# Batched token attention with convolutional ELU projections, then routed gated units

A Trainium2 kernel in raw Bass, and a series of changes to it. Each change is traced through the code, then its result is given.

The attention part is a software pipeline over 8 batches: iteration `it` prepares Q, K and V of batch `it + 1`, computes scores and row maxima of batch `it`, and finishes the exponentials, the V products and the outputs of the batches in flight. PE makes transposes and matmuls, DVE reduces maxima and combines ELU terms, ACT takes exponentials and copies out of PSUM, Pool and ACT split values into bfloat16 parts, and SP moves the parts through DRAM scratch into `q_rep` and `k_rep`. PSUM holds `ps_max` (four banks), `ps_st` (two), `ps_pv` and `ps_misc` (one each); iteration -1 has no scores, so its small products borrow other banks through `misc`. All order between engines comes from counting semaphores, and on PE the `tenants` table names the reader that must finish before a borrowed bank is written again. The gated units then read the normalised outputs from `hall`.

## The inputs

The reference program's inputs, by name, type and shape:

~~~text
x: float32 [8, 750, 128]
L0_tok_WQ: float32 [3, 128, 128]
L0_tok_WK: float32 [3, 128, 128]
L0_tok_WV: float32 [3, 128, 128]
L0_tok_BQ: float32 [128]
L0_tok_BK: float32 [128]
L0_tok_BV: float32 [128]
L0_attn_expand: float32 [128, 544]
L0_attn_project: float32 [256, 128]
L0_attn_position_bias_mult: float32 []
L0_ffn_router_w: float32 [64, 128]
L0_ffn_w1: float32 [512, 128]
L0_ffn_b1: float32 [512]
L0_ffn_w2: float32 [128, 512]
L0_ffn_b2: float32 [128]
~~~

## The kernel

This version passes the check below. Parts that the changes do not touch are left out, as marked.

~~~python
from contextlib import ExitStack
import concourse.bass as bass
from concourse import mybir
F32 = mybir.dt.float32
BF16 = mybir.dt.bfloat16
U32 = mybir.dt.uint32
ALU = mybir.AluOpType
ACT = mybir.ActivationFunctionType
AX = mybir.AxisListType
P = 128
B, LX = 8, 750
TAPS = 3
L = LX - TAPS + 1
NT = -(-L // P)
LP = NT * P
REST = L - (NT - 1) * P
XREST = LX - (NT - 1) * P
HALF = L // 2
NH, DH = 8, 16
GH = 4
NG = NH // GH
KS = 6 * DH
KM = KS + 2
STEPS = NG * 2 * NT
LAG = 16
RING = 12
def rows(t):
    return P if t < NT - 1 else REST
def token_attention(nc, ctx, hall, x, wq, wk, wv, bq, bk, bv):
    def sb(name, shape, dt):
        return ctx.enter_context(nc.sbuf_tensor(name, shape, dt))
    def psum(name, shape, dt):
        return ctx.enter_context(nc.psum_tensor(name, shape, dt))
    def sem(name):
        return ctx.enter_context(nc.semaphore(name))
# ... lines 36 to 46 left out
    parts = {n: sb("parts_" + n, [P, 3, LP], BF16) for n in "qk"}
    q_rep = sb("q_rep", [KM, 2, NH, LP], BF16)
    k_rep = sb("k_rep", [KM, 2, NH, LP], BF16)
    v_z = sb("v_z", [P, 4 * P], F32)
    v_exp = sb("v_exp", [P, 4 * P], F32)
    v_neg = sb("v_neg", [P, 4 * P], F32)
    v_hat = sb("v_hat", [P, 2, NT * NH, 32], F32)
    probs = sb("probs", [P, RING, HALF], F32)
    out_T = sb("out_T", [P, NG, LP], F32)
    inv_sum = sb("inv_sum", [P, 2, 4 * GH], F32)
    neg_max = sb("neg_max", [P, NH * NT], F32)
    max_parts = sb("max_parts", [P, P], BF16)
    max_T = sb("max_T", [2 * GH * NT, P], BF16)
    ps_max = psum("ps_max", [P, 2, 2, 512], F32)
    ps_st = psum("ps_st", [P, 2, 512], F32)
    ps_pv = psum("ps_pv", [P, 512], F32)
    ps_misc = psum("ps_misc", [P, 512], F32)
    scratch = {n: nc.dram_tensor("scratch_" + n, (3, DH, NH, LP), BF16, kind="Internal").ap() for n in "qk"}
    loaded = sem("a_loaded")
    ident_set = sem("a_ident_set")
    ones_set = sem("a_ones_set")
    padded = sem("a_padded")
    x_loaded = sem("a_x_loaded")
# ... lines 70 to 73 left out
    qk_neg = sem("a_qk_neg")
    qk_elu = sem("a_qk_elu")
    part_1 = sem("a_part_1")
    qk_resid = sem("a_qk_resid")
    part_2 = sem("a_part_2")
    qk_split = sem("a_qk_split")
    ident_steps = sem("a_ident_steps")
    scr_done = sem("a_scr_done")
    rep_done = [sem(f"a_rep_done{g}") for g in range(NG)]
    sc_full = sem("b_sc_full")
    sc_max = sem("b_sc_max")
# ... lines 85 to 87 left out
    mx_copied = sem("b_mx_copied")
    mx_rows = [sem(f"b_mx_rows{g}") for g in range(NG)]
    v_full = sem("b_v_full")
    v_biased = sem("b_v_biased")
    v_exped = sem("b_v_exped")
    v_negd = sem("b_v_negd")
    v_ready = sem("b_v_ready")
    st_full = sem("c_st_full")
    p_ready = sem("c_p_ready")
    pv_done = sem("c_pv_done")
    pv_copied = sem("c_pv_copied")
    o_turned = sem("c_o_turned")
    o_inv = sem("c_o_inv")
    o_done = sem("c_o_done")
    block = ctx.enter_context(nc.Block())
    PADDED = 7
    LOOP0, LOOPS = 1, 3
    def run(eng, body):
        for it in (-1, 0):
            body(it, it % 2, (True, it >= 0, False))
        with eng.Fori(0, LOOPS) as r:
            for u in range(2):
                body(r * 2 + (LOOP0 + u), (LOOP0 + u) % 2, (True, True, True))
        for it in (B - 1, B):
            body(it, it % 2, (False, it < B, True))
    def probs_step(it, s, stages):
        _, b, b1 = stages
        if s < LAG:
            return (it - 1, s + STEPS - LAG) if b1 else None
        return (it, s - LAG) if b and s < STEPS else None
    def first_of(it):
        return isinstance(it, int) and it < 0
    def misc(it, task):
        return ps_max[:, task % 4 // 2, task % 2, :] if first_of(it) else ps_misc
    def wait_apart(eng, sem, value):
        if not isinstance(value, int):
            value = eng.to_reg(value)
            eng.wait_ge(loaded, 16 * 6)
        eng.wait_ge(sem, value)
    @block.sync
    def _(sp):
        sp.dma_start(x_in[:, 0:NT - 1, :], x[0, 0:(NT - 1) * P, :].rearrange("(t p) c -> p t c", p=P)).then_inc(x_loaded, 16)
        sp.dma_start(x_in[0:XREST, NT - 1, :], x[0, (NT - 1) * P:LX, :]).then_inc(x_loaded, 16)
        for n, w in (("q", wq), ("k", wk), ("v", wv)):
            sp.dma_start(w_sb[n][:, :, :], w.rearrange("t i o -> i t o")).then_inc(loaded, 16)
        for n, b in (("q", bq), ("k", bk)):
            sp.dma_start(b_col[n][:, :], b.rearrange("(c o) -> c o", o=1)).then_inc(loaded, 16)
        sp.dma_start(bv_row[:, :], bass.AP(tensor=bv.tensor, offset=0, ap=[[0, P], [1, P]])).then_inc(loaded, 16)
        def replicate(odd, g):
            gs = slice(GH * g, GH * g + GH)
            for n, rep in (("q", q_rep), ("k", k_rep)):
                for r0, n_terms in ((0, 3), (3 * DH, 2), (5 * DH, 1)):
                    part = {0: 0, 3 * DH: 1, 5 * DH: 2}[r0] if n == "q" else 0
                    step = 0 if n == "q" else DH * NH * LP
                    src = bass.AP(tensor=scratch[n].tensor, offset=part * DH * NH * LP + GH * g * LP,
                                  ap=[[step, n_terms], [NH * LP, DH], [1, GH * LP]])
                    sp.dma_start(rep[r0:r0 + n_terms * DH, odd, gs, :], src).then_inc(rep_done[g], 16)
        def maxima_rows(it, odd, g):
            wait_apart(sp, mx_copied, it * NG + g + 1)
            for j in range(2):
                sp.dma_start(q_rep[KS + j:KS + j + 1, odd, GH * g:GH * g + GH, :],
                             max_T[j * GH * NT:(j + 1) * GH * NT, :]).then_inc(mx_rows[g], 16)
        def body(it, odd, stages):
            a, b, b1 = stages
            nxt = 1 - odd
            if a and not (isinstance(it, int) and it < 0):
                wait_apart(sp, x_turned, (it + 1) * 2)
                sp.dma_start(x_in[:, 0:NT - 1, :],
                             x[bass.ds(it + 1, 1), 0:(NT - 1) * P, :].rearrange("b (t p) c -> p (b t) c", p=P)).then_inc(x_loaded, 16)
                sp.dma_start(x_in[0:XREST, NT - 1, :],
                             x[bass.ds(it + 1, 1), (NT - 1) * P:LX, :].rearrange("b p c -> p (b c)")).then_inc(x_loaded, 16)
            if b:
                if b1:
                    wait_apart(sp, o_done, it * 4)
                replicate(odd, 1)
            if b1:
                maxima_rows(it - 1, nxt, 1)
            if a:
                wait_apart(sp, qk_split, (it + 1) * 4 + 4)
                if not isinstance(it, int) or it >= 0:
                    wait_apart(sp, rep_done[1], (it + 1) * 96)
                else:
                    sp.wait_ge(padded, PADDED)
                for n in "qk":
                    for j in range(3):
                        sp.dma_start(scratch[n][j].rearrange("d h l -> h d l"), parts[n][:, j, :]).then_inc(scr_done, 16)
                if b:
                    maxima_rows(it, odd, 0)
                wait_apart(sp, scr_done, (it + 1) * 96 + 96)
                if b1:
                    wait_apart(sp, p_ready, (it - 1) * 96 + 48)
                replicate(nxt, 0)
            elif b:
                maxima_rows(it, odd, 0)
        run(sp, body)
    @block.gpsimd
    def _(pool):
        pool.memset(ident[:, :], 0.0).then_inc(ident_steps, 1)
        pool.wait_ge(ident_steps, 1)
        pool.affine_select(out=ident[:, :], in_=ident[:, :], compare_op=ALU.not_equal, fill=1.0, base=0,
                           pattern=[[-1, P]], channel_multiplier=1).then_inc(ident_steps, 1)
        pool.wait_ge(ident_steps, 2)
        pool.tensor_copy(ident_bf[:, :], ident[:, :]).then_inc(ident_set, 1)
        pool.wait_ge(ident_set, 1)
        def body(it, odd, stages):
            a, b, b1 = stages
            if a:
                for i in range(4):
                    n, hh = "qk"[i // 2], i % 2
                    cols = slice(HALF * hh, HALF * hh + HALF)
                    k = (it + 1) * 4 + i + 1
                    wait_apart(pool, part_1, k)
                    pool.tensor_tensor(resid[:, i % 2, :], elu_out[:, i % 2, :], parts[n][:, 0, cols], ALU.subtract).then_inc(qk_resid, 1)
                    wait_apart(pool, part_2, k)
                    pool.tensor_tensor(parts[n][:, 2, cols], resid[:, i % 2, :], parts[n][:, 1, cols], ALU.subtract).then_inc(qk_split, 1)
                for r, nt in ((0, 4), (1, 2)):
                    wait_apart(pool, v_exped, (it + 1) * 2 + r + 1)
                    if r or not first_of(it):
                        wait_apart(pool, v_ready, (it + 1) * 2 + r)
                    pool.tensor_scalar(v_neg[:, 0:nt * P], v_exp[:, 0:nt * P], 1.0, -1.0, ALU.min, ALU.add).then_inc(v_negd, 1)
            if first_of(it):
                pool.wait_ge(v_negd, 2)
                pool.memset(k_rep[KS:KM, :, :, :], 1.0).then_inc(ones_set, 1)
                pool.wait_ge(ones_set, 1)
        run(pool, body)
    @block.scalar
    def _(act):
        act.wait_ge(loaded, 16 * 6)
        def body(it, odd, stages):
            a, b, b1 = stages
            nxt = 1 - odd
            def before(s):
                if a and s in (2, 3):
                    r = s - 2
                    lo, hi = (0, 4 * P) if r == 0 else (4 * P, LX)
                    act.wait_ge(x_turned, (it + 1) * 2 + r + 1)
                    act.copy(xT[:, nxt, lo:hi], misc(it, r)[:, 0:hi - lo]).then_inc(xT_ready, 1)
                if a and s in (4, 6, 8, 10):
                    i = (s - 4) // 2
                    act.wait_ge(qk_full, (it + 1) * 4 + i + 1)
                    if i >= 2 or not first_of(it):
                        act.wait_ge(qk_neg, (it + 1) * 4 + i - 1)
                    act.activation(elu_exp[:, i % 2, :], misc(it, 2 + i)[:, 0:HALF], ACT.Exp,
                                   bias=b_col["qk"[i // 2]][:, 0:1]).then_inc(qk_exp, 1)
                if a and s in (6, 8, 10, 12):
                    i = (s - 6) // 2
                    act.wait_ge(qk_elu, (it + 1) * 4 + i + 1)
                    if not first_of(it) and i % 2 == 0:
                        act.wait_ge(scr_done, (it + 1) * 96)
                    act.copy(parts["qk"[i // 2]][:, 0, HALF * (i % 2):HALF * (i % 2) + HALF], elu_out[:, i % 2, :]).then_inc(part_1, 1)
                if a and s in (7, 9, 11, 13):
                    i = (s - 7) // 2
                    act.wait_ge(qk_resid, (it + 1) * 4 + i + 1)
                    act.copy(parts["qk"[i // 2]][:, 1, HALF * (i % 2):HALF * (i % 2) + HALF], resid[:, i % 2, :]).then_inc(part_2, 1)
                first_half = (s - LAG + STEPS - 8) % STEPS
                if first_half % 6 == 0 and (b1 if s < LAG + 8 else b):
                    i, cb = first_half // 6, it - 1 if s < LAG + 8 else it
                    act.wait_ge(pv_done, cb * STEPS + 6 * i + 6)
                    act.copy(out_T[:, i // 2, HALF * (i % 2):HALF * (i % 2) + HALF], ps_pv[:, 0:HALF]).then_inc(pv_copied, 1)
                if (b and s == 13) or (b1 and s == 1):
                    g, mb = (0, it) if s == 13 else (1, it - 1)
                    act.wait_ge(mx_turned, mb * NG + g + 1)
                    if g:
                        act.wait_ge(mx_rows[0], mb * 32 + 32)
                    elif b1:
                        act.wait_ge(mx_rows[1], (mb - 1) * 32 + 32)
                    act.copy(max_T[:, :], ps_misc[0:2 * GH * NT, 0:P // 2].bitcast(BF16)).then_inc(mx_copied, 1)
                if a and s in (18, 22):
                    r, nt = ((0, 4), (1, 2))[(s - 18) // 4]
                    act.wait_ge(v_biased, (it + 1) * 2 + r + 1)
                    if r or not first_of(it):
                        act.wait_ge(v_negd, (it + 1) * 2 + r)
                    act.activation(v_exp[:, 0:nt * P], v_z[:, 0:nt * P], ACT.Exp).then_inc(v_exped, 1)
            for s in range(STEPS):
                before(s)
                if (c := probs_step(it, s, stages)):
                    cb, cs = c
                    kt = cs % NT
                    for j in range(GH):
                        n = GH * cs + j
                        act.wait_ge(st_full, cb * 96 + n + 1)
                        if j == 0 and not (isinstance(cb, int) and cb == 0 and cs < 3):
                            act.wait_ge(pv_done, cb * STEPS + cs - 2)
                        act.activation(probs[0:rows(kt), n % RING, :], ps_st[0:rows(kt), n % 2, 0:HALF], ACT.Exp,
                                       scale=DH ** -0.5).then_inc(p_ready, 1)
        run(act, body)
    @block.vector
    def _(dve):
        for n in "qk":
            dve.memset(parts[n][:, :, L:LP], 0.0).then_inc(padded, 1)
        dve.memset(out_T[:, :, L:LP], 1.0).then_inc(padded, 1)
        dve.memset(neg_max[:, :], 0.0).then_inc(padded, 1)
        dve.memset(max_parts[:, :], 0.0).then_inc(padded, 1)
        dve.memset(inv_sum[:, :, :], 1.0).then_inc(o_done, 4)
        dve.memset(v_hat[:, :, :, DH:32], 0.0).then_inc(padded, 1)
        dve.wait_ge(padded, PADDED - 1)
        dve.memset(v_hat[:, :, :, DH:DH + 1], 1.0).then_inc(padded, 1)
        dve.wait_ge(loaded, 16 * 6)
        def body(it, odd, stages):
            a, b, b1 = stages
            nxt = 1 - odd
            def outputs(i, r):
                nt, k = ((4, 2)[r], 2 * i + r)
                dve.wait_ge(o_turned, (it - 1) * 4 + k + 1)
                o = ps_misc[:, 0:nt * P].rearrange("p (n d) -> p n d", d=32)
                dve.reciprocal(inv_sum[:, r, 0:nt * GH], o[:, :, DH]).then_inc(o_inv, 1)
                dve.wait_ge(o_inv, (it - 1) * 4 + k + 1)
                h = hall[:, bass.ds((it - 1) * LP + 4 * r * P, nt * P)].rearrange("p (t c) -> p t c", c=P)
                dve.tensor_tensor(h[:, :, GH * DH * i:GH * DH * (i + 1)].rearrange("p t (n d) -> p t n d", d=DH),
                                  o[:, :, 0:DH].rearrange("p (t n) d -> p t n d", t=nt),
                                  inv_sum[:, r, 0:nt * GH].rearrange("p (t n) -> p t n", t=nt).unsqueeze(3).broadcast_to([P, nt, GH, DH]),
                                  ALU.mult).then_inc(o_done, 1)
            def maxima(mb, g):
                w = GH * NT
                dve.wait_ge(sc_max, mb * 48 + 24 * g + 24)
                if not (isinstance(mb, int) and mb == 0 and g == 0):
                    dve.wait_ge(mx_turned, mb * NG + g)
                dve.tensor_copy(max_parts[:, 0:w], neg_max[:, w * g:w * g + w]).then_inc(mx_hi, 1)
                dve.wait_ge(mx_hi, mb * NG + g + 1)
                dve.tensor_tensor(max_parts[:, w:2 * w], neg_max[:, w * g:w * g + w], max_parts[:, 0:w], ALU.subtract).then_inc(mx_split, 1)
            def before(s):
                if a and s in (5, 7, 9, 11):
                    i = (s - 5) // 2
                    dve.wait_ge(qk_exp, (it + 1) * 4 + i + 1)
                    dve.tensor_scalar(elu_neg[:, i % 2, :], elu_exp[:, i % 2, :], 1.0, -1.0, ALU.min, ALU.add).then_inc(qk_neg, 1)
                    dve.wait_ge(qk_neg, (it + 1) * 4 + i + 1)
                    if i >= 2 or not first_of(it):
                        dve.wait_ge(qk_split, (it + 1) * 4 + i - 1)
                    dve.scalar_tensor_tensor(elu_out[:, i % 2, :], misc(it, 2 + i)[:, 0:HALF], b_col["qk"[i // 2]][:, 0:1],
                                             elu_neg[:, i % 2, :], ALU.add, ALU.max).then_inc(qk_elu, 1)
                if b and s == 12:
                    maxima(it, 0)
                if b1 and s == 0:
                    maxima(it - 1, 1)
                if b1 and s in (15, 16):
                    outputs(0, s - 15)
                if b1 and s in (LAG + 3, LAG + 4):
                    outputs(1, s - LAG - 3)
                if a and s in (19, 23):
                    r, nt = ((0, 4), (1, 2))[(s - 19) // 4]
                    dve.wait_ge(v_negd, (it + 1) * 2 + r + 1)
                    if b1 and r == 0:
                        dve.wait_ge(pv_done, it * STEPS)
                    dve.tensor_tensor(v_hat[:, nxt, 4 * r * NH:(4 * r + nt) * NH, 0:DH],
                                      v_z[:, 0:nt * P].rearrange("p (n d) -> p n d", d=DH),
                                      v_neg[:, 0:nt * P].rearrange("p (n d) -> p n d", d=DH), ALU.max).then_inc(v_ready, 1)
                if a and s in (17, 21):
                    r, nt = ((0, 4), (1, 2))[(s - 17) // 4]
                    dve.wait_ge(v_full, (it + 1) * 2 + r + 1)
                    if r or not first_of(it):
                        dve.wait_ge(v_ready, (it + 1) * 2 + r)
                    dve.tensor_tensor(v_z[:, 0:nt * P].rearrange("p (n d) -> p n d", d=P),
                                      misc(it, 6 + r)[:, 0:nt * P].rearrange("p (n d) -> p n d", d=P),
                                      bv_row[:, :].unsqueeze(1).broadcast_to([P, nt, P]), ALU.add).then_inc(v_biased, 1)
            for s in range(STEPS):
                before(s)
                if b:
                    for n in (2 * s, 2 * s + 1):
                        g, t, j = n // 24, n % 24 // GH, n % GH
                        col = (g * GH + j) * NT + t
                        dve.wait_ge(sc_full, it * 48 + n + 1)
                        dve.tensor_reduce(neg_max[0:rows(t), col:col + 1], ps_max[0:rows(t), n % 2, :, 0:HALF],
                                          AX.XY, ALU.max, negate=True).then_inc(sc_max, 1)
        run(dve, body)
    @block.tensor
    def _(pe):
        pe.wait_ge(ident_set, 1)
        def body(it, odd, stages):
            a, b, b1 = stages
            nxt = 1 - odd
            tenants = {}
            if not first_of(it):
                tenants[0] = (v_biased, it * 2 + 2) if a or b else (o_done, it * 4)
            def take(task, reader, value):
                k = task % 4 if first_of(it) else 0
                if k in tenants:
                    pe.wait_ge(*tenants[k])
                tenants[k] = (reader, value)
                return misc(it, task)
            def constants():
                pe.wait_ge(padded, PADDED)
                pe.wait_ge(ones_set, 1)
            def scores_T(cb, cs, j):
                g, qh, kt = cs // 12, cs % 12 // NT, cs % NT
                n, h = GH * cs + j, GH * g + j
                slot = odd if cb is it else nxt
                if not (isinstance(cb, int) and cb == 0 and n < 2):
                    pe.wait_ge(p_ready, cb * 96 + n - 1)
                if cs % 12 == 0 and j == 0:
                    pe.wait_ge(mx_rows[g], cb * 32 + 32)
                pe.matmul(ps_st[0:rows(kt), n % 2, 0:HALF], k_rep[0:KM, slot, h, kt * P:kt * P + rows(kt)],
                          q_rep[0:KM, slot, h, qh * HALF:qh * HALF + HALF], start=True, stop=True).then_inc(st_full, 1)
            def scores(n):
                g, t, j = n // 24, n % 24 // GH, n % GH
                h = GH * g + j
                if n >= 2 or not isinstance(it, int) or it > 0:
                    pe.wait_ge(sc_max, it * 48 + n - 1)
                if n % 24 == 0:
                    pe.wait_ge(rep_done[g], it * 96 + 96)
                for hh in range(2):
                    last = pe.matmul(ps_max[0:rows(t), n % 2, hh, 0:HALF], q_rep[0:KS, odd, h, t * P:t * P + rows(t)],
                                     k_rep[0:KS, odd, h, hh * HALF:hh * HALF + HALF], start=True, stop=True)
                last.then_inc(sc_full, 1)
            def apply(cb, s):
                g, kt = s // 12, s % NT
                slot = odd if cb is it else nxt
                pe.wait_ge(p_ready, cb * 96 + 4 * s + 4)
                if s == 0:
                    pe.wait_ge(v_ready, cb * 2 + 2)
                if kt == 0 and not (isinstance(cb, int) and cb == 0 and s == 0):
                    pe.wait_ge(pv_copied, cb * 4 + s // NT)
                for j in range(GH):
                    n = GH * s + j
                    last = pe.matmul(ps_pv[32 * j:32 * j + 32, 0:HALF], v_hat[0:rows(kt), slot, kt * NH + GH * g + j, :],
                                     probs[0:rows(kt), n % RING, :], start=(kt == 0), stop=(kt == NT - 1),
                                     tile_position=(0, 32 * j))
                last.then_inc(pv_done, 1)
            def turn_outputs(g, r):
                nt = (4, 2)[r]
                bank = take(0, o_done, it * 4 + 2 * g + r + 1)
                pe.wait_ge(pv_copied, (it - 1) * 4 + 2 * g + 2)
                for t in range(nt):
                    last = pe.transpose(bank[:, t * P:(t + 1) * P], out_T[:, g, (4 * r + t) * P:(4 * r + t + 1) * P], ident[:, :])
                last.then_inc(o_turned, 1)
            def turn_maxima(mb, g):
                bank = take(0, mx_copied, mb * NG + g + 1)
                pe.wait_ge(mx_split, mb * NG + g + 1)
                pe.transpose(bank[:, 0:P // 2].bitcast(BF16), max_parts[:, :], ident_bf[:, :]).then_inc(mx_turned, 1)
            def after(s):
                if b1 and s == 0:
                    turn_maxima(it - 1, 1)
                if a and s in (1, 2):
# ... lines 420 to 422 left out
                    for t in ((0, 1, 2, 3), (4, 5))[s - 1]:
                        n = P if t < NT - 1 else XREST
                        last = pe.transpose(bank[:, (t % 4) * P:(t % 4) * P + n], x_in[0:n, t, :], ident[0:n, 0:n])
                    last.then_inc(x_turned, 1)
                if a and s in (3, 5, 7, 9):
                    i = (s - 3) // 2
                    bank = take(2 + i, qk_elu, (it + 1) * 4 + i + 1)
                    if i == 0:
                        if first_of(it):
                            pe.wait_ge(loaded, 16 * 6)
                        pe.wait_ge(xT_ready, (it + 1) * 2 + 2)
# ... lines 434 to 438 left out
                if b and s == 12:
                    turn_maxima(it, 0)
                if b1 and s in (14, 15):
                    turn_outputs(0, s - 14)
                if b1 and s in (LAG + 2, LAG + 3):
                    turn_outputs(1, s - LAG - 2)
                if a and s in (16, 20):
                    r, nt = ((0, 4), (1, 2))[(s - 16) // 4]
                    bank = take(6 + r, v_biased, (it + 1) * 2 + r + 1)
                    for t in range(4 * r, 4 * r + nt):
                        for tap in range(TAPS):
                            last = pe.matmul(bank[0:rows(t), (t % 4) * P:(t % 4 + 1) * P], xT[:, nxt, tap + t * P:tap + t * P + rows(t)],
                                             w_sb["v"][:, tap, :], start=(tap == 0), stop=(tap == TAPS - 1))
                    last.then_inc(v_full, 1)
            if b and not b1:
                constants()
            for s in range(STEPS):
                c = probs_step(it, s, stages)
                if c:
                    scores_T(*c, 0)
                if b:
                    scores(2 * s)
                if c:
                    scores_T(*c, 1)
                if LAG <= s < LAG + 2:
                    if b1:
                        apply(it - 1, s - LAG + STEPS - 2)
                elif c:
                    apply(c[0], c[1] - 2)
                if c:
# ... lines 469 to 475 left out
QK = 16
E2 = 256
NE, CAP = 64, 128
FFN = 512
NF = FFN // P
EPS = 1e-5
NEG = -1e30
PLACES = ([("scores", i) for i in range(NT)] + [("turn3", 0), ("logits", 0)] + [("ffn1", 0), ("ffn1", 1)]
# ... lines 484 to 486 left out
SLOT = {place: n % 4 for n, place in enumerate(PLACES)}
def gated_units(nc, ctx, hall, expand, project, pos_mult, router_T, w1_T, b1, w2_T, b2, out):
    def sb(name, shape, dt):
        return ctx.enter_context(nc.sbuf_tensor(name, shape, dt))
    def sem(name):
        return ctx.enter_context(nc.semaphore(name))
# ... lines 493 to 510 left out
    bias_fac = sb("bias_fac", [P, L], F32)
    take_out = sb("take_out", [KS, 2, 2], F32)
    half_neg = sb("half_neg", [P, NT], F32)
    mv2 = sb("mv2", [P, NT, 2], F32)
# ... lines 515 to 519 left out
    nx2T = sb("nx2T", [P, LP], F32)
    part_a = sb("part_a", [KS, L], BF16)
    left_a = sb("left_a", [KS, L], F32)
    part_b = sb("part_b", [KS, L], BF16)
    qk_rep = sb("qk_rep", [KM, 2, LP], BF16)
    gel = sb("gel", [P, 4, P], F32)
    vals = sb("vals", [P, NT, P + 1], F32)
# ... lines 527 to 562 left out
    slots = ctx.enter_context(nc.psum_tensor("slots", [P, 4, 1024], F32))
# ... lines 564 to 567 left out
    N_SETUP = 35
    S = {n: sem("g_" + n) for n in (
# ... lines 570 to 577 left out
    def run(eng, body):
        body(-1, (True, False, False))
        body(0, (True, True, False))
        body(1, (True, True, True))
        with eng.Fori(2, B - 1) as r:
            body(r, (True, True, True))
        body(B - 1, (False, True, True))
        body(B, (False, False, True))
    def wait_apart(eng, sem, value):
        if not isinstance(value, int):
            value = eng.to_reg(value)
            eng.wait_ge(loaded, 16 * 8)
        eng.wait_ge(sem, value)
    def first(it, at):
        return isinstance(it, int) and it <= at
    @block.sync
    def _(sp):
        for dst, src in ((expand_sb[:, :], expand), (project_sb[:, :, :], project.rearrange("(a p) n -> p a n", a=2)),
                         (router_sb[:, :], router_T), (w1_sb[:, :], w1_T), (w2_sb[:, :, :], w2_T.rearrange("(f p) n -> p f n", f=NF)),
                         (b1_col[:, :], b1), (b2_row[:, :], bass.AP(tensor=b2.tensor, offset=0, ap=[[0, P], [1, P]])),
                         (mult_col[:, :], bass.AP(tensor=pos_mult.tensor, offset=0, ap=[[0, P], [1, 1]]))):
            sp.dma_start(dst, src).then_inc(loaded, 16)
        def body(it, stages):
            _, y, z = stages
            if y:
                wait_apart(sp, S["y_maxT"], it + 1)
                for j in range(2):
                    sp.dma_start(qk_rep[KS + j:KS + j + 1, 0, :], nmax_T[j * NT:(j + 1) * NT, :]).then_inc(S["y_rows"], 16)
            if z:
                wait_apart(sp, S["z_out"], it)
                sp.dma_start(out[bass.ds(it - 1, 1), 0:(NT - 1) * P, :].rearrange("b (t p) c -> p (b t) c", p=P),
                             y_out[:, 0:NT - 1, :]).then_inc(S["z_stored"], 16)
                sp.dma_start(out[bass.ds(it - 1, 1), (NT - 1) * P:L, :].rearrange("b p c -> p (b c)"),
                             y_out[0:REST, NT - 1, :]).then_inc(S["z_stored"], 16)
        run(sp, body)
        sp.wait_ge(S["z_stored"], 32 * B)
    @block.gpsimd
    def _(pool):
        count = [0]
        def step(ins):
            count[0] += 1
            ins.then_inc(setup, 1)
            pool.wait_ge(setup, count[0])
        def select(t, op, fill, base, per_partition, per_column):
            step(pool.affine_select(out=t, in_=t, compare_op=op, fill=fill, base=base,
                                    pattern=[[per_column, t.shape[-1]]], channel_multiplier=per_partition))
# ... lines 624 to 644 left out
        step(pool.memset(nmax_parts[:, :], 0.0))
        step(pool.memset(qk_rep[KS:KM, 1, :], 1.0))
        pool.wait_ge(loaded, 16 * 8)
        step(pool.tensor_scalar(mult_col[:, :], mult_col[:, :], -1.0, None, ALU.mult))
# ... lines 649 to 656 left out
        def chain(sem, per, n, k, ins):
            ins.then_inc(sem, 1)
            wait_apart(pool, sem, n * per + k + 1)
        def body(it, stages):
            x, y, z = stages
            if z:
# ... lines 663 to 737 left out
    def _(act):
# ... lines 739 to 742 left out
        act.wait_ge(loaded, 16 * 8)
        def body(it, stages):
            x, y, z = stages
            if z:
                n = it - 1
                act.wait_ge(S["z_turned"], n + 1)
                if not first(it, 1):
                    act.wait_ge(S["z_f1"], n * NF)
                act.copy(nx3T[:, :], slots[:, SLOT["turn3", 0], 0:LP]).then_inc(S["z_nx3T"], 1)
                for f in range(NF):
                    act.wait_ge(S["z_f1"], n * NF + f + 1)
# ... lines 754 to 776 left out
            if x:
                n = it + 1
                act.wait_ge(S["x_turned"], n + 1)
                act.copy(nx2T[:, :], slots[:, SLOT["turn2", 0], 0:LP]).then_inc(S["x_nx2T"], 1)
            if y:
                act.wait_ge(S["y_turned"], it + 1)
                act.copy(attT[:, :], slots[:, SLOT["turn_att", 0], 0:LP]).then_inc(S["y_attT"], 1)
            if x:
                n = it + 1
                for j in range(2):
# ... lines 787 to 789 left out
                    act.copy(part_a[:, :].rearrange("p (a l) -> p a l", a=2),
                             slots[0:KS, SLOT["qk", j], :].rearrange("p (a l) -> p a l", a=2)[:, :, 0:HALF]).then_inc(S["x_part_a"], 1)
                    act.wait_ge(S["x_left"], n * 2 + j + 1)
                    act.copy(part_b[:, :], left_a[:, :]).then_inc(S["x_part_b"], 1)
                for j, (t0, nt) in enumerate(((0, 4), (4, 2))):
                    act.wait_ge(S["x_val"], n * 2 + j + 1)
# ... lines 796 to 804 left out
        def n_prev(it, j):
            return j or not first(it, -1)
        def maxima(it):
            act.wait_ge(S["y_turned_max"], it + 1)
            if not first(it, 0):
                act.wait_ge(S["y_rows"], it * 32)
            act.copy(nmax_T[:, :], slots[0:2 * NT, SLOT["turn_max", 0], 0:P // 2].bitcast(BF16)).then_inc(S["y_maxT"], 1)
        run(act, body)
    @block.vector
    def _(dve):
# ... lines 815 to 821 left out
        dve.wait_ge(setup, N_SETUP)
        def body(it, stages):
            x, y, z = stages
            if z:
# ... lines 826 to 841 left out
            def maxima(t):
                dve.wait_ge(S["y_sc"], it * NT + t + 1)
                dve.tensor_reduce(nmax[0:rows(t), t:t + 1], slots[0:rows(t), SLOT["scores", t], 0:min(P * (t + 1), L)],
                                  AX.X, ALU.max, negate=True).then_inc(S["y_max"], 1)
# ... lines 846 to 927 left out
            def split(j):
                n = it + 1
                z_ps = slots[0:KS, SLOT["qk", j], :].rearrange("p (a l) -> p a l", a=2)[:, :, 0:HALF]
                dve.wait_ge(S["x_part_a"], n * 2 + j + 1)
                dve.scalar_tensor_tensor(left_a[:, :].rearrange("p (a l) -> p a l", a=2), part_a[:, :].rearrange("p (a l) -> p a l", a=2),
                                         take_out[:, j, 0:1], z_ps, ALU.mult, ALU.add).then_inc(S["x_left"], 1)
                dve.wait_ge(S["x_part_b"], n * 2 + j + 1)
                dve.scalar_tensor_tensor(qk_rep[0:KS, j, 0:L], part_b[:, :], take_out[:, j, 1:2], left_a[:, :],
                                         ALU.mult, ALU.add).then_inc(S["x_rep"], 1)
# ... lines 937 to 958 left out
    def _(pe):
# ... lines 960 to 962 left out
        tenants = {}
        def body(it, stages):
            x, y, z = stages
            if not first(it, 0) and not (isinstance(it, int) and it > B - 1):
# ... lines 967 to 969 left out
            def take(name, i, reader, value):
                k = SLOT[name, i]
                if k in tenants:
                    pe.wait_ge(*tenants[k])
                tenants[k] = (S[reader], value)
                return slots[:, k, :]
            def pieces(lo, hi):
                return [(a, min(b, hi)) for a, b in ((lo, 512), (512, 1024)) if a < min(b, hi)] if lo < 512 else [(lo, hi)]
            def turn(slot, src):
                for t in range(NT):
                    last = pe.transpose(slot[:, t * P:(t + 1) * P], src[:, t, :], ident[:, :])
                return last
            def ffn1(f):
                n = it - 1
                o = take("ffn1", f, "z_hid", n * NF + f + 1)
                for h in range(2):
                    last = pe.matmul(o[:, 512 * h:512 * h + HALF], w1_sb[:, f * P:(f + 1) * P], nx3T[:, h * HALF:(h + 1) * HALF],
                                     start=True, stop=True)
                last.then_inc(S["z_f1"], 1)
# ... lines 989 to 1108 left out
def build(nc, x, wq, wk, wv, bq, bk, bv, expand, project, pos_mult, router_T, w1_T, b1, w2_T, b2, out):
    with ExitStack() as whole:
        hall = whole.enter_context(nc.sbuf_tensor("hall", [P, B * LP], F32))
        with ExitStack() as ctx:
            token_attention(nc, ctx, hall, x, wq, wk, wv, bq, bk, bv)
        with ExitStack() as ctx:
            gated_units(nc, ctx, hall, expand, project, pos_mult, router_T, w1_T, b1, w2_T, b2, out)
def kernel(**inputs):
# ... lines 1117 to 1119 left out
    def plain(name):
        return np.ascontiguousarray(inputs[name])
# ... lines 1122 to 1135 left out
    args = [nc.dram_tensor(n, a.shape, mybir.dt.from_np(a.dtype), kind="ExternalInput").ap() for n, a in arrays.items()]
    args.append(nc.dram_tensor("out_h", (B, L, P), F32, kind="ExternalOutput").ap())
# ... lines 1138 to 1140 left out
~~~

## The check

Each version is built for the chip and then run in the instruction-level simulator with its race detector on. The run must end, and the outputs must be finite and agree with the reference within bounds. A version can fail by a data race (a PSUM bank conflict among them), a semaphore race, a deadlock, NaN or inf, wrong values, a read of memory that it has not written, or a refusal by the build. The simulator fills memory that was never written with NaN and refuses most reads of bytes that still belong to an earlier tile.

## Change 1, to the kernel above

~~~diff
--- before.py
+++ after.py
@@ -162,6 +162,8 @@
                 replicate(odd, 1)
             if b1:
                 maxima_rows(it - 1, nxt, 1)
+            if b:
+                maxima_rows(it, odd, 0)
             if a:
                 wait_apart(sp, qk_split, (it + 1) * 4 + 4)
                 if not isinstance(it, int) or it >= 0:
@@ -171,14 +173,10 @@
                 for n in "qk":
                     for j in range(3):
                         sp.dma_start(scratch[n][j].rearrange("d h l -> h d l"), parts[n][:, j, :]).then_inc(scr_done, 16)
-                if b:
-                    maxima_rows(it, odd, 0)
                 wait_apart(sp, scr_done, (it + 1) * 96 + 96)
                 if b1:
                     wait_apart(sp, p_ready, (it - 1) * 96 + 48)
                 replicate(nxt, 0)
-            elif b:
-                maxima_rows(it, odd, 0)
         run(sp, body)
     @block.gpsimd
     def _(pool):
@@ -200,15 +198,15 @@
                     pool.tensor_tensor(resid[:, i % 2, :], elu_out[:, i % 2, :], parts[n][:, 0, cols], ALU.subtract).then_inc(qk_resid, 1)
                     wait_apart(pool, part_2, k)
                     pool.tensor_tensor(parts[n][:, 2, cols], resid[:, i % 2, :], parts[n][:, 1, cols], ALU.subtract).then_inc(qk_split, 1)
+                if first_of(it):
+                    pool.wait_ge(qk_split, 4)
+                    pool.memset(k_rep[KS:KM, :, :, :], 1.0).then_inc(ones_set, 1)
+                    pool.wait_ge(ones_set, 1)
                 for r, nt in ((0, 4), (1, 2)):
                     wait_apart(pool, v_exped, (it + 1) * 2 + r + 1)
                     if r or not first_of(it):
                         wait_apart(pool, v_ready, (it + 1) * 2 + r)
                     pool.tensor_scalar(v_neg[:, 0:nt * P], v_exp[:, 0:nt * P], 1.0, -1.0, ALU.min, ALU.add).then_inc(v_negd, 1)
-            if first_of(it):
-                pool.wait_ge(v_negd, 2)
-                pool.memset(k_rep[KS:KM, :, :, :], 1.0).then_inc(ones_set, 1)
-                pool.wait_ge(ones_set, 1)
         run(pool, body)
     @block.scalar
     def _(act):
@@ -239,11 +237,6 @@
                     i = (s - 7) // 2
                     act.wait_ge(qk_resid, (it + 1) * 4 + i + 1)
                     act.copy(parts["qk"[i // 2]][:, 1, HALF * (i % 2):HALF * (i % 2) + HALF], resid[:, i % 2, :]).then_inc(part_2, 1)
-                first_half = (s - LAG + STEPS - 8) % STEPS
-                if first_half % 6 == 0 and (b1 if s < LAG + 8 else b):
-                    i, cb = first_half // 6, it - 1 if s < LAG + 8 else it
-                    act.wait_ge(pv_done, cb * STEPS + 6 * i + 6)
-                    act.copy(out_T[:, i // 2, HALF * (i % 2):HALF * (i % 2) + HALF], ps_pv[:, 0:HALF]).then_inc(pv_copied, 1)
                 if (b and s == 13) or (b1 and s == 1):
                     g, mb = (0, it) if s == 13 else (1, it - 1)
                     act.wait_ge(mx_turned, mb * NG + g + 1)
@@ -258,13 +251,28 @@
                     if r or not first_of(it):
                         act.wait_ge(v_negd, (it + 1) * 2 + r)
                     act.activation(v_exp[:, 0:nt * P], v_z[:, 0:nt * P], ACT.Exp).then_inc(v_exped, 1)
+            def copy_outputs(s):
+                cs = (s - LAG) % STEPS
+                if cs % NT == 1 and (b1 if s <= LAG + 1 else b):
+                    cb, i = (it - 1, cs // NT - 1) if s < LAG else (it, cs // NT - 1)
+                    if i < 0:
+                        cb, i = cb - 1, NG * 2 - 1
+                    if isinstance(cb, int) and cb < 0:
+                        return
+                    act.wait_ge(pv_done, cb * STEPS + NT * i + NT)
+                    act.copy(out_T[:, i // 2, HALF * (i % 2):HALF * (i % 2) + HALF], ps_pv[:, 0:HALF]).then_inc(pv_copied, 1)
             for s in range(STEPS):
                 before(s)
-                if (c := probs_step(it, s, stages)):
+                c = probs_step(it, s, stages)
+                if not c:
+                    copy_outputs(s)
+                if c:
                     cb, cs = c
                     kt = cs % NT
                     for j in range(GH):
                         n = GH * cs + j
+                        if j == GH - 1:
+                            copy_outputs(s)
                         act.wait_ge(st_full, cb * 96 + n + 1)
                         if j == 0 and not (isinstance(cb, int) and cb == 0 and cs < 3):
                             act.wait_ge(pv_done, cb * STEPS + cs - 2)
~~~

The change issues `maxima_rows(it, odd, 0)` before the scratch stores, moves the `k_rep` memset ahead of the `v_neg` steps, and moves the `out_T` copies into `copy_outputs`. Two things are to be checked: whether every read of `ps_max` made through `misc` in iteration -1 ends before `scores` first writes there, and whether each `pv_done` count awaited in `copy_outputs` is reachable before PE needs the following `p_ready`.

In iteration -1 `misc(it, 6 + r)` gives tasks 6 and 7 the indices 2 and 3, so the V products lie in `ps_max[:, 1, 0, :]` and `ps_max[:, 1, 1, :]`, one 2048-byte bank each. DVE reads them into `v_z` and raises `v_biased`. PE enters iteration 0 through `constants`, which waits for `padded` and for `ones_set` at 1. The memset behind `ones_set` now follows `qk_split` at 4, which leads back through `part_1` to `qk_elu` at 4: tasks 2 to 5, not `v_biased`. `rep_done[0]` at 96 starts from the same `qk_split`. `scores` for n = 1 skips its `sc_max` wait, since `n >= 2` is false and `it` is 0, and writes `ps_max[..., 1, 0, ...]`. DVE's read of task 6 is unordered against that write. The Trainium skill's PSUM page states that such a pair in one bank and quadrant is a collision that the hardware does not arbitrate.

The second place holds: at cs = 7 `copy_outputs` awaits `cb * STEPS + 6`, reached by `apply(cb, 5)` in the same PE step. That needs `p_ready` at 24 of the batch, and ACT has issued 31. The bank race remains.

Verdict: it fails with a data race.

Result: the version failed with a data race.

~~~text
PsumBankConflict: PSUM bank conflict (core 0): PE WRITE(ps_max) and the earlier DVE READ(ps_max) both use PSUM bank 2, partitions 0-31, and nothing orders them: the earlier instruction is DVE instruction #17 and engine PE is only synchronized with DVE instructions through #16. Two engines may not access one 2048-byte PSUM bank within the same 32-partition quadrant at the same time, reads included and whether or not their bytes overlap (here partitions 0-127 on DVE and 0-127 on PE): the bank is one single-ported RAM per partition and the hardware does not arbitrate. On trn2 the NEFF runs to completion and NRT reports TRAINIUM_NC_ERROR_TYPE_PSUM_COLLISION (NRT_EXEC_COMPLETED_WITH_ERR, code 1004), a colliding read can return corrupted data and a colliding Activation or DVE write is mostly dropped; measured for every pairing of a PE write, an Activation read or write and a DVE read or write in one block, clean across quadrants and across banks. Order the two with a semaphore wait, or put them on different banks. (neuron-cc's scheduler fences such pairs, in a pass concourse does not run; Tile serializes the accesses to each PSUM bank.)
[cut]
~~~

## Change 2, to the kernel above

~~~diff
--- before.py
+++ after.py
@@ -118,7 +118,9 @@
     def first_of(it):
         return isinstance(it, int) and it < 0
     def misc(it, task):
-        return ps_max[:, task % 4 // 2, task % 2, :] if first_of(it) else ps_misc
+        if not first_of(it):
+            return ps_misc
+        return ps_max[:, task % 4 // 2, task % 2, :] if task < 6 else ps_st[:, 0, :]
     def wait_apart(eng, sem, value):
         if not isinstance(value, int):
             value = eng.to_reg(value)
@@ -162,6 +164,8 @@
                 replicate(odd, 1)
             if b1:
                 maxima_rows(it - 1, nxt, 1)
+            if b:
+                maxima_rows(it, odd, 0)
             if a:
                 wait_apart(sp, qk_split, (it + 1) * 4 + 4)
                 if not isinstance(it, int) or it >= 0:
@@ -171,14 +175,10 @@
                 for n in "qk":
                     for j in range(3):
                         sp.dma_start(scratch[n][j].rearrange("d h l -> h d l"), parts[n][:, j, :]).then_inc(scr_done, 16)
-                if b:
-                    maxima_rows(it, odd, 0)
                 wait_apart(sp, scr_done, (it + 1) * 96 + 96)
                 if b1:
                     wait_apart(sp, p_ready, (it - 1) * 96 + 48)
                 replicate(nxt, 0)
-            elif b:
-                maxima_rows(it, odd, 0)
         run(sp, body)
     @block.gpsimd
     def _(pool):
@@ -239,11 +239,6 @@
                     i = (s - 7) // 2
                     act.wait_ge(qk_resid, (it + 1) * 4 + i + 1)
                     act.copy(parts["qk"[i // 2]][:, 1, HALF * (i % 2):HALF * (i % 2) + HALF], resid[:, i % 2, :]).then_inc(part_2, 1)
-                first_half = (s - LAG + STEPS - 8) % STEPS
-                if first_half % 6 == 0 and (b1 if s < LAG + 8 else b):
-                    i, cb = first_half // 6, it - 1 if s < LAG + 8 else it
-                    act.wait_ge(pv_done, cb * STEPS + 6 * i + 6)
-                    act.copy(out_T[:, i // 2, HALF * (i % 2):HALF * (i % 2) + HALF], ps_pv[:, 0:HALF]).then_inc(pv_copied, 1)
                 if (b and s == 13) or (b1 and s == 1):
                     g, mb = (0, it) if s == 13 else (1, it - 1)
                     act.wait_ge(mx_turned, mb * NG + g + 1)
@@ -258,13 +253,28 @@
                     if r or not first_of(it):
                         act.wait_ge(v_negd, (it + 1) * 2 + r)
                     act.activation(v_exp[:, 0:nt * P], v_z[:, 0:nt * P], ACT.Exp).then_inc(v_exped, 1)
+            def copy_outputs(s):
+                cs = (s - LAG) % STEPS
+                if cs % NT == 1 and (b1 if s <= LAG + 1 else b):
+                    cb, i = (it - 1, cs // NT - 1) if s < LAG else (it, cs // NT - 1)
+                    if i < 0:
+                        cb, i = cb - 1, NG * 2 - 1
+                    if isinstance(cb, int) and cb < 0:
+                        return
+                    act.wait_ge(pv_done, cb * STEPS + NT * i + NT)
+                    act.copy(out_T[:, i // 2, HALF * (i % 2):HALF * (i % 2) + HALF], ps_pv[:, 0:HALF]).then_inc(pv_copied, 1)
             for s in range(STEPS):
                 before(s)
-                if (c := probs_step(it, s, stages)):
+                c = probs_step(it, s, stages)
+                if not c:
+                    copy_outputs(s)
+                if c:
                     cb, cs = c
                     kt = cs % NT
                     for j in range(GH):
                         n = GH * cs + j
+                        if j == GH - 1:
+                            copy_outputs(s)
                         act.wait_ge(st_full, cb * 96 + n + 1)
                         if j == 0 and not (isinstance(cb, int) and cb == 0 and cs < 3):
                             act.wait_ge(pv_done, cb * STEPS + cs - 2)
@@ -356,10 +366,10 @@
             a, b, b1 = stages
             nxt = 1 - odd
             tenants = {}
-            if not first_of(it):
+            if not (isinstance(it, int) and it <= 0):
                 tenants[0] = (v_biased, it * 2 + 2) if a or b else (o_done, it * 4)
             def take(task, reader, value):
-                k = task % 4 if first_of(it) else 0
+                k = (4 if task >= 6 else task % 4) if first_of(it) else 0
                 if k in tenants:
                     pe.wait_ge(*tenants[k])
                 tenants[k] = (reader, value)
@@ -367,12 +377,15 @@
             def constants():
                 pe.wait_ge(padded, PADDED)
                 pe.wait_ge(ones_set, 1)
+                pe.wait_ge(qk_elu, 4)
             def scores_T(cb, cs, j):
                 g, qh, kt = cs // 12, cs % 12 // NT, cs % NT
                 n, h = GH * cs + j, GH * g + j
                 slot = odd if cb is it else nxt
                 if not (isinstance(cb, int) and cb == 0 and n < 2):
                     pe.wait_ge(p_ready, cb * 96 + n - 1)
+                elif n == 0:
+                    pe.wait_ge(v_biased, 2)
                 if cs % 12 == 0 and j == 0:
                     pe.wait_ge(mx_rows[g], cb * 32 + 32)
                 pe.matmul(ps_st[0:rows(kt), n % 2, 0:HALF], k_rep[0:KM, slot, h, kt * P:kt * P + rows(kt)],
~~~

The change puts the first iteration's V products in `ps_st[:, 0, :]`, adjusts the `tenants` and PE waits, issues `maxima_rows(it, odd, 0)` earlier, and moves the `out_T` copies into `copy_outputs`. Two things are to be checked: whether `ps_max`, `ps_st` and `ps_misc` are each free when iteration 0 first writes them, and whether `copy_outputs` waits only for `pv_done` counts that PE can reach.

Tasks 0 to 5 of iteration -1 use `ps_max`. PE awaits `xT_ready` at 2 before task 2, so ACT's reads of tasks 0 and 1 are over; `constants` awaits `qk_elu` at 4, one count per DVE read of tasks 2 to 5, each behind ACT's `qk_exp`. Tasks 6 and 7 share `ps_st[:, 0, :]` under key 4, so task 7 waits for `v_biased` at 1. The first `scores_T` waits for `v_biased` at 2, and n = 1 goes to `ps_st[:, 1, :]`. `ps_misc` is unused in iteration -1, so iteration 0 needs no first tenant; iteration 1 starts from `v_biased` at 4, the last reader of iteration 0. All three are free.

`copy_outputs` acts at cs = 7, 13 and 19 and awaits `cb * 24 + cs - 1`, which `apply(cb, cs - 2)` reaches in the same PE step. Up to there PE needs `p_ready` at 4 * cs of the batch, and ACT has issued 4 * cs + 3. At cs = 1 the count is that of `apply(it - 1, 23)` at s = 17, whose exponentials ended their issue at s = 15. Every count is reachable.

Verdict: it passes the check.

Result: the version passed the check.

## Change 3, on top of change 2

~~~diff
--- before.py
+++ after.py
@@ -200,15 +200,15 @@
                     pool.tensor_tensor(resid[:, i % 2, :], elu_out[:, i % 2, :], parts[n][:, 0, cols], ALU.subtract).then_inc(qk_resid, 1)
                     wait_apart(pool, part_2, k)
                     pool.tensor_tensor(parts[n][:, 2, cols], resid[:, i % 2, :], parts[n][:, 1, cols], ALU.subtract).then_inc(qk_split, 1)
+                if first_of(it):
+                    pool.wait_ge(qk_split, 4)
+                    pool.memset(k_rep[KS:KM, :, :, :], 1.0).then_inc(ones_set, 1)
+                    pool.wait_ge(ones_set, 1)
                 for r, nt in ((0, 4), (1, 2)):
                     wait_apart(pool, v_exped, (it + 1) * 2 + r + 1)
                     if r or not first_of(it):
                         wait_apart(pool, v_ready, (it + 1) * 2 + r)
                     pool.tensor_scalar(v_neg[:, 0:nt * P], v_exp[:, 0:nt * P], 1.0, -1.0, ALU.min, ALU.add).then_inc(v_negd, 1)
-            if first_of(it):
-                pool.wait_ge(v_negd, 2)
-                pool.memset(k_rep[KS:KM, :, :, :], 1.0).then_inc(ones_set, 1)
-                pool.wait_ge(ones_set, 1)
         run(pool, body)
     @block.scalar
     def _(act):
@@ -377,7 +377,6 @@
             def constants():
                 pe.wait_ge(padded, PADDED)
                 pe.wait_ge(ones_set, 1)
-                pe.wait_ge(qk_elu, 4)
             def scores_T(cb, cs, j):
                 g, qh, kt = cs // 12, cs % 12 // NT, cs % NT
                 n, h = GH * cs + j, GH * g + j
~~~

The change moves the `k_rep` memset ahead of the `v_neg` steps, behind a wait on `qk_split`, and drops the `qk_elu` wait from `constants`. Two things are to be checked: whether `ones_set` at 1 implies that all reads of `ps_max` through `misc` in iteration -1 have ended, and whether the V reads of `ps_st[:, 0, :]` end before `scores_T` first writes there.

`ones_set` is raised once, by the memset behind `pool.wait_ge(qk_split, 4)`. The fourth `qk_split` step waits for `part_2` at 4, that ACT copy for `qk_resid` at 4, that Pool step for `part_1` at 4, and that ACT copy for `qk_elu` at 4. The four `qk_elu` counts come from the DVE instructions that read tasks 2 to 5 out of `ps_max`. Each of them waits for its `qk_neg`, which waits for `qk_exp`, so ACT's reads of the same tasks are over as well. Tasks 0 and 1 are read by the `xT` copies, and PE awaits `xT_ready` at 2 before task 2. `ones_set` at 1 thus implies the end of every `ps_max` read, without the dropped line.

Tasks 6 and 7 have `misc` return `ps_st[:, 0, :]`, read only by the two `v_biased` instructions of iteration -1. The first `scores_T`, with `cb` 0 and n = 0, still runs `pe.wait_ge(v_biased, 2)` before it writes `ps_st[..., 0, ...]`. n = 1 writes `ps_st[..., 1, ...]`, which V never used. Both reads end before the overwrite.

Verdict: it passes the check.

Result: the version passed the check.

## Change 4, on top of change 3

~~~diff
--- before.py
+++ after.py
@@ -377,14 +377,13 @@
             def constants():
                 pe.wait_ge(padded, PADDED)
                 pe.wait_ge(ones_set, 1)
+                pe.wait_ge(qk_elu, 4)
             def scores_T(cb, cs, j):
                 g, qh, kt = cs // 12, cs % 12 // NT, cs % NT
                 n, h = GH * cs + j, GH * g + j
                 slot = odd if cb is it else nxt
                 if not (isinstance(cb, int) and cb == 0 and n < 2):
                     pe.wait_ge(p_ready, cb * 96 + n - 1)
-                elif n == 0:
-                    pe.wait_ge(v_biased, 2)
                 if cs % 12 == 0 and j == 0:
                     pe.wait_ge(mx_rows[g], cb * 32 + 32)
                 pe.matmul(ps_st[0:rows(kt), n % 2, 0:HALF], k_rep[0:KM, slot, h, kt * P:kt * P + rows(kt)],
~~~

The change removes the `v_biased` wait before the first `scores_T` matmul and adds a wait for `qk_elu` at 4 to `constants`. Two things are to be checked: whether the remaining waits order the V reads of `ps_st[:, 0, :]` before `scores_T` first writes there, and whether the waits in `constants` order the reads of `ps_max` in iteration -1 before the first `scores`.

V's two products of iteration -1 lie in `ps_st[:, 0, :]` and are read by the two DVE instructions that raise `v_biased`. ACT's second `v_exp` step awaits `v_biased` at 2, Pool's second `v_neg` step awaits `v_exped` at 2, and DVE at s = 23 of iteration -1 awaits `v_negd` at 2. Every DVE instruction of iteration 0 is queued behind that wait, the first `tensor_reduce` with its `sc_max` count included. PE runs `scores(2 * s)` for n = 2 at s = 1 and there awaits `sc_max` at 1. The first `scores_T` comes at s = 16, later in PE's own stream, so both V reads have ended before it writes `ps_st[..., 0, ...]`.

`constants` awaits `qk_elu` at 4. Four DVE instructions raise it, each after reading one of tasks 2 to 5 from `ps_max`, and each behind `qk_neg` and so behind ACT's `qk_exp` read of that task. Tasks 0 and 1 were read by the `xT` copies, and PE awaited `xT_ready` at 2 before task 2. The first `scores` therefore finds all four banks free.

Verdict: it passes the check.

Result: the version passed the check.

## Change 5, on top of change 3

~~~diff
--- before.py
+++ after.py
@@ -383,8 +383,6 @@
                 slot = odd if cb is it else nxt
                 if not (isinstance(cb, int) and cb == 0 and n < 2):
                     pe.wait_ge(p_ready, cb * 96 + n - 1)
-                elif n == 0:
-                    pe.wait_ge(v_biased, 2)
                 if cs % 12 == 0 and j == 0:
                     pe.wait_ge(mx_rows[g], cb * 32 + 32)
                 pe.matmul(ps_st[0:rows(kt), n % 2, 0:HALF], k_rep[0:KM, slot, h, kt * P:kt * P + rows(kt)],
~~~

The change removes the `v_biased` wait that the first `scores_T` matmul of batch 0 makes, and adds no wait elsewhere. Two things are to be checked: whether `ones_set` at 1 orders the reads of `ps_max` in iteration -1 before the first `scores`, and whether the `mx_rows[0]` wait orders both V reads of `ps_st[:, 0, :]` before `scores_T` overwrites it.

The memset that raises `ones_set` stands behind `pool.wait_ge(qk_split, 4)`. Four `qk_split` steps need `part_2` at 4, which needs `qk_resid` at 4, then `part_1` at 4, then `qk_elu` at 4. Those are DVE's four reads of tasks 2 to 5 in `ps_max`, each after ACT's `qk_exp` read of the same task. ACT's reads of tasks 0 and 1 end with `xT_ready` at 2, which PE itself awaits before task 2. `constants` thus orders every such read before the first `scores`.

The first `scores_T` awaits `mx_rows[0]` at 32, two transfers of 16. SP issues them after `mx_copied` at 1, ACT's copy follows `mx_turned` at 1, PE's transpose follows `mx_split` at 1, and DVE issues that `mx_split` subtraction at s = 12 of iteration 0. DVE's stream has by then passed the `v_negd` wait at 2 of s = 23 in iteration -1. `v_negd` at 2 needs `v_exped` at 2, which needs `v_biased` at 2: both V reads of `ps_st[:, 0, :]` have completed. n = 1 writes the other half, `ps_st[..., 1, ...]`, which V never held.

Verdict: it passes the check.

Result: the version passed the check.
